# A change to a kernel

A Trainium2 kernel in Tile. Each change is traced through the code before it is run; then its result is given, and at the end why.

## The inputs

From the reference program:

~~~python
kernel_name = 'mk_gps_d4_gnn_r16_1f8160'
~~~

The reference program's inputs, by name, type and shape:

~~~text
x: float32 [3125, 256]
src: int32 [50000]
dst: int32 [50000]
edge_weight: float32 [50000]
L0_gnn_W: float32 [256, 256]
L0_gnn_att_src: float32 [4, 64]
L0_gnn_att_dst: float32 [4, 64]
L0_gnn_bias: float32 [256]
L0_gnn_gamma: float32 [256]
L0_gnn_beta: float32 [256]
L0_mix_w_qkv: float32 [256, 768]
L0_mix_b_qkv: float32 [768]
L0_mix_kln_g: float32 [32]
L0_mix_kln_b: float32 [32]
L0_mix_vln_g: float32 [32]
L0_mix_vln_b: float32 [32]
L0_mix_w1: float32 [256, 256]
L0_mix_b1: float32 [256]
L0_mix_w2: float32 [256, 256]
L0_mix_b2: float32 [256]
L0_ffn_gate_w: float32 [256, 8]
L0_ffn_gate_b: float32 [8]
L0_ffn_W1: float32 [8, 256, 512]
L0_ffn_b1: float32 [8, 512]
L0_ffn_W2: float32 [8, 512, 256]
L0_ffn_b2: float32 [8, 256]
L1_gnn_c1_w1: float32 [256, 256]
L1_gnn_c1_b1: float32 [256]
L1_gnn_c1_w2: float32 [256, 256]
L1_gnn_c1_b2: float32 [256]
L1_gnn_c1_g: float32 [256]
L1_gnn_c1_b: float32 [256]
L1_gnn_bn1_g: float32 [256]
L1_gnn_bn1_b: float32 [256]
L1_gnn_c2_w1: float32 [256, 256]
L1_gnn_c2_b1: float32 [256]
L1_gnn_c2_w2: float32 [256, 256]
L1_gnn_c2_b2: float32 [256]
L1_gnn_c2_g: float32 [256]
L1_gnn_c2_b: float32 [256]
L1_gnn_bn2_g: float32 [256]
L1_gnn_bn2_b: float32 [256]
L1_mix_W_qkv: float32 [256, 384]
L1_mix_W_out: float32 [128, 256]
L1_mix_b_out: float32 [256]
L1_ffn_Wg: float32 [256, 8]
L1_ffn_bg: float32 [8]
L1_ffn_bias: float32 [8]
L1_ffn_W1: float32 [8, 256, 512]
L1_ffn_b1: float32 [8, 512]
L1_ffn_W2: float32 [8, 512, 256]
L1_ffn_b2: float32 [8, 256]
L2_gnn_W: float32 [256, 256]
L2_gnn_att_src: float32 [8, 32]
L2_gnn_att_dst: float32 [8, 32]
L2_gnn_bias: float32 [256]
L2_gnn_gamma: float32 [256]
L2_gnn_beta: float32 [256]
L2_mix_W_qkv: float32 [256, 768]
L2_mix_b_qkv: float32 [768]
L2_mix_W_out: float32 [256, 256]
L2_mix_b_out: float32 [256]
L2_ffn_attention_mask: float32 [8, 1, 1, 256]
L2_ffn_wr: float32 [256, 1]
L2_ffn_br: float32 [1]
L2_ffn_w1: float32 [256, 1024]
L2_ffn_b1: float32 [1024]
L2_ffn_w2: float32 [1024, 256]
L2_ffn_b2: float32 [256]
L3_gnn_W1: float32 [256, 512]
L3_gnn_b1: float32 [512]
L3_gnn_W2: float32 [512, 512]
L3_gnn_b2: float32 [512]
L3_gnn_W3: float32 [512, 256]
L3_gnn_b3: float32 [256]
L3_mix_wq: float32 [256, 256]
L3_mix_wk: float32 [256, 256]
L3_mix_wv: float32 [256, 256]
L3_mix_wo: float32 [256, 256]
L3_mix_bo: float32 [256]
L3_mix_ln_k_g: float32 [64]
L3_mix_ln_k_b: float32 [64]
L3_mix_ln_v_g: float32 [64]
L3_mix_ln_v_b: float32 [64]
L3_ffn_Wr: float32 [256, 8]
L3_ffn_br: float32 [8]
L3_ffn_ln_g: float32 [8, 256]
L3_ffn_ln_b: float32 [8, 256]
L3_ffn_W1: float32 [8, 256, 1024]
L3_ffn_b1: float32 [8, 1024]
L3_ffn_W2: float32 [8, 1024, 256]
L3_ffn_b2: float32 [8, 256]
~~~

## The kernel

This version passes the check below. Parts that the changes do not touch are left out, as marked.

~~~python
import math
from contextlib import ExitStack
import concourse.bass as bass
import concourse.tile as tile
from concourse import bass_isa, mybir
from concourse._compat import with_exitstack
from concourse.masks import make_identity
F32 = mybir.dt.float32
BF16 = mybir.dt.bfloat16
I32 = mybir.dt.int32
AF = mybir.ActivationFunctionType
ALU = mybir.AluOpType
AX = mybir.AxisListType
ET = mybir.EngineType
PSUM = bass.MemoryType.PSUM
DRAM = bass.MemoryType.DRAM
P = 128
N = 3125
D = 256
NB = 25
NP = NB * P
LAST = N - (NB - 1) * P
BB = 5
E = 50000
EP, EC = 125, 400
NC = 391
NS = 416
G = 4
NE = 8
ES = 56
DX = D + 4
# ... lines 32 to 34 left out
LOW = -1e30
QS = NS // 4
RS = 16
NR = 40
# ... lines 39 to 46 left out
def bc(ap, shape):
    idx, full = [], []
    own = list(ap.shape)
    for n in shape:
        if n is None:
            idx.append(slice(None))
            full.append(own.pop(0))
        else:
            idx.append(None)
            full.append(n)
    assert not own
    return ap[tuple(idx)].to_broadcast(full)
class Net:
    def __init__(self, ctx, tc, a, out):
# ... lines 61 to 63 left out
        self.dram = ctx.enter_context(tc.tile_pool(name="dram", bufs=1, space=DRAM))
        self.ident = c.tile([P, P], F32, name="ident")
        make_identity(nc, self.ident)
        self.cols = c.tile([P, P], F32, name="cols")
        nc.gpsimd.iota(self.cols, pattern=[[1, P]], base=0, channel_multiplier=0,
                       allow_small_or_imprecise_dtypes=True)
        self.row = c.tile([P, 1], F32, name="row")
        nc.gpsimd.iota(self.row, pattern=[[0, 1]], base=0, channel_multiplier=1,
                       allow_small_or_imprecise_dtypes=True)
        self.before = c.tile([P, P], F32, name="before")
        nc.vector.tensor_scalar(self.before, self.cols, self.row, None, op0=ALU.is_lt)
        self.earlier = c.tile([P, P], F32, name="earlier")
        nc.vector.tensor_scalar(self.earlier, self.cols, self.row, None, op0=ALU.is_gt)
        self.real = c.tile([P, 1], F32, name="real")
        nc.vector.tensor_scalar(self.real, self.row, float(LAST), None, op0=ALU.is_lt)
        self.low = c.tile([P, NE, NE], F32, name="low")
        nc.gpsimd.iota(self.low, pattern=[[1, NE], [-1, NE]], base=0, channel_multiplier=0,
                       allow_small_or_imprecise_dtypes=True)
        nc.vector.tensor_scalar(self.low, self.low, 0.0, None, op0=ALU.is_gt)
        self.first = c.tile([P, NE], F32, name="first")
        nc.gpsimd.iota(self.first, pattern=[[NP, NE]], base=1, channel_multiplier=0,
                       allow_small_or_imprecise_dtypes=True)
        self.ones = c.tile([P, P], F32, name="ones")
# ... lines 87 to 94 left out
        nc.gpsimd.iota(self.goes, pattern=[[P, NB], [NP, 2]], base=0, channel_multiplier=1,
                       allow_small_or_imprecise_dtypes=True)
# ... lines 97 to 100 left out
    def pool(self, name, bufs, space=None, side=None):
        more = {} if space is None else dict(space=space)
        return self.tc.tile_pool(name=name, bufs=bufs, side=side, reuse_waits="tile", **more)
# ... lines 104 to 113 left out
    def rows(self, pool, name):
        w = self.a[name]
        n = w.shape[-1]
        t = pool.tile([P, n], F32, name=name + "_rows")
        self.nc.sync.dma_start(t, bass.AP(tensor=w.tensor, offset=w.offset, ap=[[0, P], [1, n]]))
        return t
    def edges(self):
        nc, tc, c = self.nc, self.tc, self.ec
        self.src = c.tile([P, NS], I32, name="src")
        self.dl = c.tile([P, NS], F32, name="dl")
        self.ew = c.tile([P, NS], F32, name="ew")
        self.blk = c.tile([1, NS], I32, name="blk")
        self.gathers = c.tile([1, 1], I32, name="gathers")
# ... lines 127 to 136 stand in the diff
            nc.sync.dma_start(dst, self.a["dst"])
            nxt = p.tile([EP, EC], I32, name="nxt")
# ... lines 139 to 142 left out
            srcs = p.tile([EP, EC], I32, name="srcs")
            nc.sync.dma_start(srcs, self.a["src"])
            ws = p.tile([EP, EC], F32, name="ws")
# ... lines 146 to 176 left out
        with self.pool("slot", 1, side="right") as p, self.pool("slot_ps", 1, PSUM) as ps:
            fl = p.tile([1, 2, NC], F32, name="fl")
# ... lines 179 to 225 left out
            for i in range(4):
                nc.gpsimd.indirect_dma_start(out=got[:, i, :], out_offset=None, in_=lv,
                                             in_offset=bass.IndirectOffsetOnAxis(ap=chunk[:, i:i + 1], axis=0))
            rows = p.tile([n, 3, 4, P], F32, name="rows")
# ... lines 230 to 248 left out
            for j, out in enumerate((self.src, self.dl, self.ew)):
                q = ps.tile([P, NS], F32, name="tr", bufs=2)
                for i in range(4):
                    nc.tensor.transpose(q[:, i * n:(i + 1) * n], rows[:, j, i, :], self.ident[:n, :n])
                nc.vector.tensor_copy(out, q)
            q = ps.tile([1, NS], F32, name="bt")
            for i in range(4):
                nc.tensor.matmul(q[:, i * n:(i + 1) * n], b[:, i:i + 1], self.ident[:n, :n], start=True, stop=True)
            nc.vector.tensor_copy(self.blk, q)
            self.runs(rows[:, 1], b)
# ... lines 259 to 265 stand in the diff
            nc.vector.tensor_scalar(after, dl, float(P), None, op0=ALU.is_ge)
            ends = p.tile([n, 2, 4], F32, name="ends")
            v = p.tile([n, 4, P], F32, name="v")
            nc.vector.scalar_tensor_tensor(v, before, 1000.0, dl, op0=ALU.mult, op1=ALU.add)
            nc.vector.tensor_reduce(ends[:, 0], v, axis=AX.X, op=ALU.min)
# ... lines 271 to 276 stand in the diff
            d = p.tile([n, 4, P], F32, name="d")
            nc.vector.memset(d[:, :, 0:1], 1.0)
            nc.vector.tensor_tensor(d[:, :, 1:], dl[:, :, 1:], dl[:, :, :P - 1], ALU.is_gt)
# ... lines 280 to 294 stand in the diff
            fl = p.tile([P, 2, NS], F32, name="fl2")
            for j in range(2):
                q = ps.tile([P, NS], F32, name="fl", bufs=2)
                for i in range(4):
                    nc.tensor.matmul(q[:, i * n:(i + 1) * n], wide[:, j, i, :], self.ident[:n, :n],
                                     start=True, stop=True)
                nc.scalar.copy(fl[:, j, :], q)
            first, last = fl[:NE, 0, :], fl[:NE, 1, :]
            nc.vector.memset(self.links, 1.0)
            nc.vector.tensor_tensor(self.links[:, 1, 1:], first[:, 1:], last[:, :NS - 1], ALU.not_equal)
# ... lines 305 to 335 stand in the diff
                self.pool("so_ps", 1, PSUM) as ps:
            di = p.tile([EP, EC], I32, name="di")
# ... lines 338 to 345 left out
            for b in range(nk):
                oh = p2.tile([EP, EC], F32, name="oh")
                nc.vector.tensor_scalar(oh, key, float(b), None, op0=ALU.is_equal, op1=ALU.add,
                                        accum_out=cnt[:, b:b + 1])
            after = p.tile([P, P], F32, name="after")
# ... lines 351 to 354 left out
            all_ = p.tile([P, nk], F32, name="all")
            nc.vector.tensor_copy(all_, q[:, 0, :])
            zero = p.tile([P, EC], F32, name="zero")
# ... lines 358 to 363 left out
            at = p.tile([EP, EC], F32, name="at")
            nc.vector.memset(at, 0.0)
            for b in range(nk):
                oh = p2.tile([EP, EC], F32, name="oh")
# ... lines 368 to 397 left out
        self.nc.scalar.activation(out, x, AF.Identity, bias=off[:, i:i + 1], scale=rs[:, i:i + 1])
# ... lines 399 to 406 left out
    def tok(self, q, xT, t, w, cols=slice(None), bias=None):
        nc, nk = self.nc, w.shape[1]
        if bias is not None:
            nc.tensor.matmul(q, self.ones3, bias, start=True, stop=False)
        for k in range(nk):
            nc.tensor.matmul(q, xT[:, k, t * P:(t + 1) * P], w[:, k, cols],
                             start=(k == 0 and bias is None), stop=(k == nk - 1))
    def three(self, row, out, left, parts, name):
        nc = self.nc
        for k in range(3):
            v = left if k else row
            nc.vector.tensor_copy(parts[:, k, :], v)
            if k < 2:
                nc.vector.tensor_tensor(left, v, parts[:, k, :], ALU.subtract)
        d = self.dram.tile(list(parts.shape), BF16, name=name)
        nc.sync.dma_start(d, parts)
        nc.sync.dma_start(out, d.rearrange("o k f -> (o k) f"))
        return out
# ... lines 425 to 436 left out
    def feat(self, q, xT, s, n, w, f0, more=()):
# ... lines 438 to 441 left out
    def norm_group(self, p, ps, b, keep_xn=False, each=None, turn=True):
# ... lines 443 to 457 left out
    def norm_x(self, ps=None, **how):
# ... lines 459 to 470 left out
    def one_hot(self, pool, g, cols=None, **more):
        oh = pool.tile([P, G, P], F32, name="oh", **more)
# ... lines 473 to 476 left out
        at = agg.rearrange("p t w -> p (t w)")[:, bass.ds(self.block_of(t, ET.DVE) * w, w)]
# ... lines 478 to 481 left out
    def gather_sum(self, pool, ps, table, w, agg, weighted=False, ahead=7, steps=None, cols=None):
# ... lines 483 to 485 left out
        for g in range(NS // G):
# ... lines 487 to 489 left out
                    m = pool.tile([P, n, w], F32, name="msg", bufs=ahead)
                self.gather(m[:, j % n, :], table, g * G + j)
                msg.append(m[:, j % n, :])
            if weighted and cols is not None:
                for j in range(G):
                    nc.scalar.mul(msg[j], msg[j], self.ew[:, g * G + j:g * G + j + 1])
                oh = self.one_hot(pool, g, cols, bufs=3)
            elif weighted:
                oh = pool.tile([P, G, P], F32, name="oh", bufs=3)
# ... lines 499 to 502 left out
            else:
                oh = self.one_hot(pool, g)
# ... lines 505 to 511 left out
    def sum_group(self, ps, oh, msg, w):
        n = 512 // w or 1
        out = []
        for j in range(G):
            if j % n == 0:
                q = ps.tile([P, 512], F32, name="g", bufs=4)
            r = q[:, (j % n) * w:(j % n + 1) * w]
# ... lines 519 to 525 stand in the diff
        M = nh * H
        lo, hi = ((self.lo_rows, self.hi_rows), (self.lo2_rows, self.hi2_rows))[kk - 1]
        rows = self.dram.tile([H, NS, P], F32, name=f"terms{H}")
        BG, LG = 1, 2
        tab = self.dram.tile([NP, H], F32, name=f"tab{H}")
        nc.sync.dma_start(tab.rearrange("(t p) h -> p t h", p=P), al)
        with self.pool("st", 1) as p, self.pool("st2", 2) as p2, \
# ... lines 533 to 546 left out
            dl = self.dl[:, 3 * QS:]
# ... lines 548 to 550 left out
            own = p.tile([P, 1], I32, name="own")
# ... lines 552 to 555 left out
            mine = p.tile([P, 1], F32, name="mine")
            nc.vector.tensor_copy(mine, own)
            head = p.tile([P, 1], F32, name="head")
# ... lines 559 to 572 left out
            def look_up(g):
                lw, hw = wide(lo, g, P, "lw"), wide(hi, g, M, "hw")
                oh = p2.tile([P, kk, G * P], BF16, name="ohl")
# ... lines 576 to 583 left out
            def select(g, hw, q):
                pr = p2.tile([P, G * P], F32, name="pr")
                picked = nc.vector.scalar_tensor_tensor(pr[:M], hw[:M], mine[:M], q[:M], op0=ALU.is_equal,
                                                        op1=ALU.mult)
                q3 = ps.tile([H, G * P], F32, name="q3")
                nc.tensor.matmul(q3, pick[:M], pr[:M], start=True, stop=True)
                if g % BG == 0:
                    self._out = p2.tile([H, BG * G * P], F32, name="outr")
                nc.scalar.copy(self._out[:, (g % BG) * G * P:(g % BG + 1) * G * P], q3)
                if g % BG == BG - 1:
# ... lines 594 to 600 stand in the diff
                part = ase[:, i * QS:(i + 1) * QS, :]
                if i < 3:
                    nc.sync.dma_start(v, rows[:, i * QS:(i + 1) * QS].rearrange("h t e -> t h e"))
                    nc.vector.tensor_tensor(v, v, bc(pen[:, i], [None, H, None]), ALU.add)
                else:
                    nc.vector.tensor_tensor(part, part, bc(far[:, 0], [None, None, H]), ALU.add)
                for h0 in range(0, H, 4):
                    q = ps.tile([P, 512], F32, name="tr")
                    for h in range(4):
                        if i < 3:
                            nc.tensor.transpose(q[:, h * QS:(h + 1) * QS], v[:, h0 + h, :], self.ident[:QS, :QS])
                        else:
                            nc.tensor.transpose(q[:QS, h * P:(h + 1) * P], part[:, :, h0 + h], self.ident)
                    if i < 3:
                        nc.scalar.copy(part[:, :, h0:h0 + 4], q[:, :4 * QS].rearrange("p (h t) -> p t h", h=4))
                    else:
# ... lines 617 to 625 stand in the diff
            for g in range(ng + 1):
                if g < ng:
# ... lines 628 to 630 left out
                done = g * G
                for i in range(2):
                    if (i + 1) * QS <= done - 3 * G < (i + 1) * QS + G:
                        scan(i)
                if g == (ng - 12 if H > 4 else ng):
                    with tc.issue_after(picked.ins):
# ... lines 637 to 709 stand in the diff
        state = {}
        heads = agg[:, :, :D].rearrange("p t (h c) -> p t h c", h=H)
        with ExitStack() as own:
            steps = side(own)
            msgs = own.enter_context(self.pool("msgs", 5))
            ps = own.enter_context(self.pool("gat_ps", 1, PSUM))
# ... lines 716 to 725 stand in the diff
                for j in range(n):
                    at = self.block_of(t0 + j, ET.Activation) * (6 * H)
                    nc.scalar.copy(rows[:, j, :], dmf[:, bass.ds(at, 6 * H)])
                state["pd", k] = pd, ohT, rows
            def look(k, i):
                pd, ohT, rows = state["pd", k]
                for j in range(i * G, (i + 1) * G):
                    nc.tensor.matmul(pd[:, j].rearrange("p s h k -> p (s h k)"), ohT[:, j, :], rows[:, j, :],
                                     start=True, stop=True)
            def weights(k):
                t0, n = k * Z * G, Z * G
# ... lines 737 to 746 stand in the diff
            def fetch(g):
                msg = msgs.tile([P, G, W], F32, name="msg")
                for j in range(G):
                    self.gather(msg[:, j, :D], htab, g * G + j)
                state["msg", g] = msg
            def scale(g):
                msg = state["msg", g]
# ... lines 754 to 762 stand in the diff
                out = []
                for j in range(G):
                    q = ps.tile([P, 512], F32, name="g", bufs=2)[:, :W]
                    nc.tensor.matmul(q, oh[:, j, :], msg[:, j, :], start=True, stop=True)
# ... lines 767 to 770 left out
            look(0, 1)
            weights(0)
# ... lines 773 to 783 stand in the diff
                    k = g // Z
                    if g % Z == 0:
# ... lines 786 to 796 left out
                    next(steps, None)
                if g < ng and during is not None:
# ... lines 799 to 824 stand in the diff
            for i in range(BB):
                nc.scalar.activation(o[:, i, :], o[:, i, :], AF.Identity, bias=off[:, i:i + 1], scale=rs[:, i:i + 1])
            between()
            nc.vector.tensor_tensor(o, o, bc(gamma, [None, BB, None]), ALU.mult)
            between()
            nc.vector.tensor_tensor(self.x[:, s], self.x[:, s], o, ALU.add)
            between()
            if then is not None:
# ... lines 833 to 845 left out
        nc.vector.tensor_reduce(m, v, axis=AX.X, op=ALU.add)
# ... lines 847 to 857 left out
    def through(self, pool, ps, wT, bd, w, own=False):
# ... lines 859 to 874 left out
    def key_values(self, mw, mp, ps, w, bias, gb, hc, bd, nb=BB):
# ... lines 876 to 886 left out
        zero = mw.tile([1, D], F32, name="zero")
# ... lines 888 to 929 left out
        nc.vector.tensor_scalar(nbv, bv, float(N), None, op0=ALU.mult)
# ... lines 931 to 945 left out
        mp = own.enter_context(self.pool("mix2", 2))
        mz = own.enter_context(self.pool("mix1", 1))
        ps = own.enter_context(self.pool("mix_ps", 2, PSUM))
        pre = "L0_mix_"
        w = self.weight(mw, pre + "w_qkv")
        bias = self.row_of_three(mw, pre + "b_kv")
# ... lines 952 to 988 left out
        pre = "L1_mix_"
# ... lines 990 to 1030 left out
    def mix2(self, mw, own):
        nc, tc = self.nc, self.tc
        mp = own.enter_context(self.pool("mix2", 2))
        mz = own.enter_context(self.pool("mix1", 1))
        ps = own.enter_context(self.pool("mix_ps", 2, PSUM))
        pre = "L2_mix_"
        w, wo = self.weight(mw, pre + "W_qkv"), self.weight(mw, pre + "W_out")
        bias, bq, bv = self.row_of_three(mw, pre + "b_qkv"), self.plain(mw, pre + "b_q"), self.plain(mw, pre + "b_v")
        fr = mw.tile([P, NB, 2], F32, name="fr")
        def steps():
            self.add_rows(mz, "L2_gnn_beta", pre + "b_out")
            self.centre(mz, w[:, :, :512], D)
            self.centre(mz, bias[0:1, None, :512], D)
            q = ps.tile([P, 512], F32, name="mm")
            for k in range(2):
# ... lines 1046 to 1059 stand in the diff
            for t in range(NB):
                n = LAST if t == NB - 1 else P
                q = ps.tile([P, 512], F32, name="mm")
                self.tok(q, self.xT, t, w, slice(0, 512), bias=bias3[:, :512])
                qk = mp.tile([P, 2, D], F32, name="qk")
                s2 = mp.tile([P, 2], F32, name="s2")
                for s in range(2):
                    nc.scalar.activation(qk[:, s, :], q[:, s * D:(s + 1) * D], AF.Square, accum_out=s2[:, s:s + 1])
# ... lines 1068 to 1111 left out
            for k in range(2):
# ... lines 1113 to 1115 left out
                nc.scalar.copy(vo[:, k, :], q)
            q = ps.tile([P, 512], F32, name="mm")[0:1, :D]
            for j in range(2):
                nc.tensor.matmul(q, bv[:, j:j + 1], wo[:, j, :], start=(j == 0), stop=(j == 1))
            bo = mz.tile([3, D], F32, name="bo")
            nc.scalar.copy(bo[0:1], q)
            parts = room().bitcast(BF16)[:, :3 * D].rearrange("o (k f) -> o k f", k=3)
# ... lines 1123 to 1129 stand in the diff
                    nc.scalar.activation(q2[:, k, :n], q, AF.Square, bias=bq[:, k:k + 1])
                yield
                for i in range(n // P):
                    t = s // P + i
                    q = ps.tile([P, 512], F32, name="mm")
                    self.tok(q[:, :D], q2, i, ko)
                    self.tok(q[:, D:], self.xT, t, vo, bias=bo3)
# ... lines 1137 to 1141 left out
    def mix3(self, mw, own, ps):
        tc = self.tc
        mp = own.enter_context(self.pool("mix2", 2))
        mz = own.enter_context(self.pool("mix1", 1))
        pre = "L3_mix_"
# ... lines 1147 to 1166 left out
        parts = pool.tile([P, 3, f], BF16, name="sp3")
# ... lines 1168 to 1174 left out
    def mixture(self, whole, mark, pre, names, kind, gate, gate_b, H, act, twice=False, affine=None):
# ... lines 1176 to 1188 left out
        def begin(own, ps=None):
# ... lines 1190 to 1249 left out
            at = r.tile([P, BB, 2], F32, name="at")
            last = r.tile([P, BB], F32, name="last")
            nc.vector.tensor_reduce(last, pos, axis=AX.X, op=ALU.max)
            both = r.tile([P, BB], F32, name="both")
# ... lines 1254 to 1287 left out
                zero = p.tile([P, NE], F32, name="zero")
# ... lines 1289 to 1309 left out
                q = few.tile([P, ES], F32, name="own")
                nc.tensor.matmul(q, self.ones[0:1, :], place, start=True, stop=True)
                own, void = (p.tile([P, ES], F32, name=n) for n in ("own", "void"))
# ... lines 1313 to 1411 left out
        nc.vector.tensor_reduce(m, lg, axis=AX.X, op=ALU.max)
# ... lines 1413 to 1419 left out
        nc.vector.tensor_reduce(s, e, axis=AX.X, op=ALU.add)
        if guard:
            none = pool.tile([P, nb], F32, name="none")
# ... lines 1423 to 1428 left out
        other, own = bc(v, [None, None, n, None]), bc(v, [None, None, None, n])
# ... lines 1430 to 1436 left out
        nc.vector.tensor_reduce(sel, gt, axis=AX.X, op=ALU.add)
# ... lines 1438 to 1451 left out
                zeros = pool.tile([P, DX], F32, name="zeros")
# ... lines 1453 to 1480 left out
        pre = f"L1_gnn_c{i}_"
        w1, w2 = self.weight(pool, pre + "w1"), self.weight(pool, pre + "w2")
        b1, b2 = self.three_of(pool, pre + "b1"), self.plain(pool, pre + "b2")
        g, be = self.plain(pool, pre + "g"), self.plain(pool, pre + "b")
        tab = self.dram.tile([NP, D], F32, name=pre + "tab")
        agg = pool.tile([P, NB, D], F32, name="agg")
# ... lines 1487 to 1533 left out
            self.rooms = c.tile([P, NR, 2 * NB], BF16, name="rooms")
# ... lines 1535 to 1592 left out
        for t0, n in units:
# ... lines 1594 to 1621 left out
        pre = "L2_ffn_"
        p = whole.enter_context(self.pool("kept", 1, side="right"))
        lp = whole.enter_context(self.pool("kept2", 2, side="right"))
        ps = whole.enter_context(self.pool("kept_ps", 4, PSUM))
# ... lines 1626 to 1656 left out
                junk = lp.tile([P, D], F32, name="junk")
# ... lines 1658 to 1679 left out
                base = r.tile([P, 1], I32, name="base")
# ... lines 1681 to 1712 left out
                both = r.tile([P, 2, NB], F32, name="both")
# ... lines 1714 to 1750 left out
        junk = p.tile([P, NS], F32, name="junk")
# ... lines 1752 to 1754 left out
        nc.vector.tensor_scalar(diag, self.ident, col, None, op0=ALU.mult)
# ... lines 1756 to 1766 left out
        zero = p.tile([P, NB], F32, name="zero")
# ... lines 1768 to 1778 left out
        nc.vector.tensor_reduce(blk, le, axis=AX.X, op=ALU.add)
        for of, to in ((start, s), (first[:, :NB], f), (first[:, 1:], e)):
# ... lines 1781 to 1783 left out
        nc.vector.scalar_tensor_tensor(s, s, float(RS), f, op0=ALU.mult, op1=ALU.add)
        nc.vector.tensor_tensor(slots, e, s, ALU.subtract)
        nc.vector.tensor_scalar(s, s, float(NS), None, op0=ALU.min)
# ... lines 1787 to 1794 left out
        W = NR * RS
        n = RB * RS
        M = NB * n
        at, slots = (p.tile(s, t, name=x) for s, t, x in (([1, NR], I32, "at"), ([P, NR], F32, "slots")))
        ident, ones, less = (p.tile([P, P], BF16, name=x) for x in ("identb", "onesb", "lessb"))
# ... lines 1800 to 1876 left out
    def counts(self, p, ps, cols):
# ... lines 1878 to 1890 left out
        for u in range(NR):
            T = p.tile([P, NB, P], BF16, name="T", bufs=2)
# ... lines 1893 to 1935 left out
            def three(v, *to):
                for k, t in enumerate(to):
                    nc.scalar.copy(t, v)
                    if k < 2:
                        nc.vector.tensor_tensor(v, v, t, ALU.subtract)
# ... lines 1941 to 2117 left out
    def layer3(self):
        nc, tc = self.nc, self.tc
        with ExitStack() as whole:
            begin, route, rest = self.mixture(whole, 2, "L3_ffn_", ("W1", "b1", "W2", "b2"), "again", "L3_ffn_Wr",
# ... lines 2122 to 2131 left out
            with cmp.Else():
                self.dense3(begin, route)
            yield
            rest()
    def store(self):
        nc = self.nc
        o = self.out
# ... lines 2139 to 2145 stand in the diff
        self.long, self.short, self.names = long, short, names
    def tile(self, shape, dtype, name, **more):
        long = name in self.names or name.startswith("L")
        return (self.long if long else self.short).tile(shape, dtype, name=name, **more)
@with_exitstack
def tile_gps(ctx: ExitStack, tc: tile.TileContext, a: dict, out: bass.AP):
    net = Net(ctx, tc, a, out)
    net.deg = net.c.tile([P, NB], F32, name="deg")
    with net.pool("edges", 1) as net.ec:
        with net.pool("xT", 1) as net.xp:
            net.xT = net.xp.tile([P, 2, NP], F32, name="xT")
            last = net.layer3()
# ... lines 2158 to 2222 left out
~~~

## The check

Each version is built for the chip and then run in the instruction-level simulator with its race detector on. The run must end, and the outputs must be finite and agree with the reference within bounds. A version can fail by a data race, a semaphore race, a deadlock, NaN or inf, wrong values, a read of memory that it has not written, or a refusal by the build. The simulator fills memory that was never written with NaN and refuses most reads of bytes that still belong to an earlier tile. Tile gives a tile its slot at its first write; tiles of one tag take their slots in the order in which the code first writes them, while other ready work may be reordered; a deadlock over slots is found when the kernel is built. The race detector takes semaphore waits and drains, with what follows from them, as order. Queue order serves between TensorE's matmuls and transposes, except in the row-tile case below; on another engine it does not order a compute instruction's write after an earlier compute instruction's read, whatever the distance. It also counts as data races, when nothing orders them, two engines on one PSUM bank and 32-partition quadrant, reads included; two matmuls from different row tiles of one tiling mode into one bank and quadrant; and two Pool instructions in which different Q7 cores both read or both write the same 16 partitions, the cores being counted from each operand's start partition. A wait on an engine's compute instruction covers its earlier compute instructions. Most reads of SBUF or PSUM bytes last written under another tensor's name are refused, padding included.

## Change 1, to the kernel above

~~~diff
--- before.py
+++ after.py
@@ -127,10 +127,10 @@
         self.counted = self.dram.tile([NP, NB * P], BF16, name="counted")
         self.dl_rows, self.lo_rows, self.hi_rows, self.lo2_rows, self.hi2_rows = (
             self.dram.tile([NS, P], BF16, name=n) for n in ("dl_rows", "lo_rows", "hi_rows", "lo2_rows", "hi2_rows"))
-        self.marks = self.rc.tile([QS, 3, 4, P], F32, name="marks")
+        self.marks = self.rc.tile([QS, 2, 4, P], F32, name="marks")
+        self.sides = self.rc.tile([QS, 2, 4, P], BF16, name="sides")
         self.links = self.rc.tile([NE, 2, NS], F32, name="links")
-        self.last = self.rc.tile([P, NB], I32, name="last")
-        self.none = self.rc.tile([P, NB], F32, name="none")
+        self.islast = self.rc.tile([P, NS], BF16, name="islast")
         listed = self.dram.tile([NC * P, 4], F32, name="listed")
         with self.pool("edge", 1, side="right") as p:
             dst = p.tile([EP, EC], I32, name="dst")
@@ -259,7 +259,8 @@
     def runs(self, dl, b):
         nc, tc, n = self.nc, self.tc, QS
         with self.pool("run", 1, side="right") as p, self.pool("run_ps", 1, PSUM) as ps:
-            reset, pen, later = (self.marks[:, i] for i in range(3))
+            reset, pen = (self.marks[:, i] for i in range(2))
+            later, earlier = (self.sides[:, i] for i in range(2))
             before = p.tile([n, 4, P], F32, name="before")
             nc.vector.tensor_scalar(before, dl, 0.0, None, op0=ALU.is_lt)
             after = p.tile([n, 4, P], F32, name="after")
@@ -271,6 +272,8 @@
             nc.vector.tensor_tensor(later, v, bc(ends[:, 0], [None, None, P]), ALU.is_gt)
             nc.vector.scalar_tensor_tensor(v, after, -1000.0, dl, op0=ALU.mult, op1=ALU.add)
             nc.vector.tensor_reduce(ends[:, 1], v, axis=AX.X, op=ALU.max)
+            nc.vector.tensor_tensor(earlier, v, bc(ends[:, 1], [None, None, P]), ALU.is_lt)
+            nc.vector.tensor_scalar(earlier, earlier, LOW, None, op0=ALU.mult)
             nc.vector.tensor_tensor(before, before, after, ALU.add)
             nc.vector.tensor_scalar(pen, before, LOW, None, op0=ALU.mult)
             nc.vector.tensor_scalar(later, later, LOW, None, op0=ALU.mult)
@@ -280,15 +283,8 @@
             nc.vector.tensor_tensor(v, d, before, ALU.is_gt)
             nc.vector.memset(v[:, :, 0:1], 1.0)
             nc.vector.tensor_scalar(reset, v, LOW, None, op0=ALU.mult)
-            g = p.tile([n, 4, P], F32, name="g")
             b128 = p.tile([n, 4], F32, name="b128")
             nc.vector.tensor_scalar(b128, b, float(P), None, op0=ALU.mult)
-            nc.vector.tensor_tensor(g, dl, bc(b128, [None, None, P]), ALU.add)
-            nc.vector.tensor_scalar(before, before, 1.0, -1e6, op0=ALU.min, op1=ALU.mult)
-            nc.vector.tensor_tensor(g, g, before, ALU.add)
-            nc.vector.tensor_scalar(g, g, -1.0, None, op0=ALU.max)
-            table = self.dram.tile([NS, P], F32, name="nodes")
-            nc.sync.dma_start(table.rearrange("(k t) e -> t k e", k=4), g)
             nc.vector.tensor_tensor(ends, ends, bc(b128, [None, 2, None]), ALU.add)
             wide = p.tile([n, 2, 4, P], F32, name="wide")
             nc.vector.tensor_copy(wide, bc(ends, [None, None, None, P]))
@@ -305,31 +301,20 @@
             nc.vector.tensor_tensor(self.links[:, 0, 1:], first[:, 1:], last[:, 1:], ALU.not_equal)
             nc.vector.tensor_tensor(self.links[:, 0, :], self.links[:, 0, :], self.links[:, 1, :], ALU.max)
             nc.vector.tensor_scalar(self.links, self.links, LOW, None, op0=ALU.mult)
-            node = p.tile([P, NB], F32, name="node")
-            nc.gpsimd.iota(node, pattern=[[P, NB]], base=0, channel_multiplier=1, allow_small_or_imprecise_dtypes=True)
-            k = p.tile([P, NB], F32, name="k")
-            for t in range(NB):
-                junk = p.tile([P, NS], F32, name="junk", bufs=2)
-                nc.vector.tensor_scalar(junk, fl[:, 0, :], node[:, t:t + 1], None, op0=ALU.is_le, op1=ALU.add,
-                                        accum_out=k[:, t:t + 1])
-            nc.vector.tensor_scalar(k, k, -1.0, 0.0, op0=ALU.add, op1=ALU.max)
-            ki = p.tile([P, NB], I32, name="ki")
-            nc.vector.tensor_copy(ki, k)
-            at = p.tile([P, NB, P], F32, name="at")
-            for t in range(NB):
-                nc.gpsimd.indirect_dma_start(out=at[:, t, :], out_offset=None, in_=table,
-                                             in_offset=bass.IndirectOffsetOnAxis(ap=ki[:, t:t + 1], axis=0))
-            places = p.tile([P, P], F32, name="places")
-            nc.vector.tensor_scalar(places, self.cols, 1.0, None, op0=ALU.add)
-            for t in range(NB):
-                nc.vector.scalar_tensor_tensor(at[:, t, :], at[:, t, :], node[:, t:t + 1], places,
-                                               op0=ALU.is_equal, op1=ALU.mult)
-            e = p.tile([P, NB], F32, name="e")
-            nc.vector.tensor_reduce(e, at, axis=AX.X, op=ALU.max)
-            nc.vector.tensor_scalar(self.none, e, 0.0, LOW, op0=ALU.is_equal, op1=ALU.mult)
-            nc.vector.tensor_scalar(e, e, -1.0, 0.0, op0=ALU.add, op1=ALU.max)
-            nc.vector.scalar_tensor_tensor(e, k, float(P), e, op0=ALU.mult, op1=ALU.add)
-            nc.vector.tensor_copy(self.last, e)
+            ends_here = p.tile([1, NS], F32, name="ends_here")
+            nc.vector.memset(ends_here[:, NS - 1:], 1.0)
+            nc.vector.tensor_scalar(ends_here[:, :NS - 1], self.links[0:1, 1, 1:], 0.0, None, op0=ALU.is_lt)
+            q = ps.tile([n, 4], F32, name="eh")
+            for i in range(4):
+                nc.tensor.matmul(q[:, i:i + 1], ends_here[:, i * n:(i + 1) * n], self.ones[0:1, 0:1],
+                                 start=True, stop=True)
+            nc.vector.tensor_copy(v[:, :, :P - 1], d[:, :, 1:])
+            nc.vector.tensor_copy(v[:, :, P - 1], q)
+            nc.vector.tensor_tensor(v, v, before, ALU.is_gt)
+            q = ps.tile([P, NS], F32, name="fl", bufs=2)
+            for i in range(4):
+                nc.tensor.transpose(q[:, i * n:(i + 1) * n], v[:, i, :], self.ident[:n, :n])
+            nc.vector.tensor_copy(self.islast, q)
     def sort_by(self, rec, nk, what, to):
         nc, tc = self.nc, self.tc
         with self.pool("so", 1) as p, self.pool("so2", 2) as p2, \
@@ -519,7 +504,7 @@
             self.summed = self.nc.tensor.matmul(r, oh[:, j, :], msg[j], start=True, stop=True)
             out.append(r)
         return out
-    def source_terms(self, pool, al, H, ase, segm):
+    def source_terms(self, pool, al, H, ase, mxe):
         nc, tc = self.nc, self.tc
         kk = 2 if H > 4 else 1
         nh = (NB + kk - 1) // kk
@@ -594,7 +579,13 @@
                     s, n = g // BG * BG * G, (g % BG + 1) * G
                     nc.sync.dma_start(rows[:, s:s + n].rearrange("h t e -> h (t e)"), self._out[:, :n * P])
                 return picked
-            reset, pen, later = (self.marks[:, i] for i in range(3))
+            reset, pen = (self.marks[:, i] for i in range(2))
+            later, earlier = (self.sides[:, i] for i in range(2))
+            behind = self.marks.rearrange("t i j e -> t (i j e)")
+            between = p.tile([H, NS], F32, name="between")
+            nc.vector.memset(between[:, NS - 1:], LOW)
+            nc.vector.tensor_tensor(between[:, :NS - 1], self.links[:H, 0, :NS - 1], self.links[:H, 1, 1:], ALU.add)
+            begs = p.tile([H, NS], F32, name="begs")
             vals, ends = {}, p.tile([H, NS], F32, name="ends")
             def scan(i):
                 v = p.tile([QS, H, P], F32, name=f"v{i}")
@@ -617,9 +608,15 @@
                         nc.scalar.copy(v[:, h0:h0 + 4, :], q[:QS].rearrange("t (h e) -> t h e", h=4))
                 for h in range(H):
                     nc.vector.tensor_tensor_scan(v[:, h, :], reset[:, i], v[:, h, :], LOW, ALU.add, ALU.max)
-                q = ps.tile([H, QS], F32, name="ce", bufs=1)
-                nc.tensor.transpose(q, v[:, :, P - 1], self.ident[:QS, :QS])
-                nc.vector.tensor_copy(ends[:, i * QS:(i + 1) * QS], q)
+                for h in range(H):
+                    at = i * P + 1
+                    nc.vector.tensor_tensor_scan(v[:, h, ::-1], behind[:, at:at + P][:, ::-1], v[:, h, ::-1], LOW,
+                                                 ALU.add, ALU.max)
+                q = ps.tile([H, 2, QS], F32, name="ce", bufs=1)
+                nc.tensor.transpose(q[:, 0], v[:, :, P - 1], self.ident[:QS, :QS])
+                nc.tensor.transpose(q[:, 1], v[:, :, 0], self.ident[:QS, :QS])
+                nc.vector.tensor_copy(ends[:, i * QS:(i + 1) * QS], q[:, 0])
+                nc.vector.tensor_copy(begs[:, i * QS:(i + 1) * QS], q[:, 1])
                 vals[i] = v
             held = {}
             ng = 3 * QS // G
@@ -637,73 +634,73 @@
                         scan(3)
             scan(2)
             nc.vector.tensor_tensor_scan(ends, self.links[:H, 0, :], ends, LOW, ALU.add, ALU.max)
-            over = p.tile([H, NS], F32, name="over")
-            nc.vector.memset(over[:, 0:1], LOW)
-            nc.vector.tensor_tensor(over[:, 1:], ends[:, :NS - 1], self.links[:H, 1, 1:], ALU.add)
-            q = ps.tile([QS, 4, H], F32, name="ov", bufs=1)
+            nc.vector.tensor_tensor_scan(begs[:, ::-1], between[:, ::-1], begs[:, ::-1], LOW, ALU.add, ALU.max)
+            over = p.tile([H, 2, NS], F32, name="over")
+            nc.vector.memset(over[:, 0, 0:1], LOW)
+            nc.vector.memset(over[:, 1, NS - 1:], LOW)
+            nc.vector.tensor_tensor(over[:, 0, 1:], ends[:, :NS - 1], self.links[:H, 1, 1:], ALU.add)
+            nc.vector.tensor_tensor(over[:, 1, :NS - 1], begs[:, 1:], self.links[:H, 1, 1:], ALU.add)
+            q = ps.tile([QS, 4, 2, H], F32, name="ov", bufs=1)
             for i in range(4):
-                nc.tensor.transpose(q[:, i, :], over[:, i * QS:(i + 1) * QS], self.ident[:H, :H])
-            ov = p.tile([QS, 4, H], F32, name="ovs")
+                for j in range(2):
+                    nc.tensor.transpose(q[:, i, j, :], over[:, j, i * QS:(i + 1) * QS], self.ident[:H, :H])
+            ov = p.tile([QS, 4, 2, H], F32, name="ovs")
             nc.vector.tensor_copy(ov, q)
             for i in range(4):
-                r = p.tile([QS, P, H], F32, name="r", bufs=8 // H)
-                for h in range(H):
-                    nc.vector.scalar_tensor_tensor(r[:, :, h], later[:, i], ov[:, i, h:h + 1], vals[i][:, h, :],
-                                                   op0=ALU.add, op1=ALU.max)
-                nc.sync.dma_start(segm[i * QS * P:(i + 1) * QS * P].rearrange("(t e) h -> t (e h)", e=P),
-                                  r.rearrange("t e h -> t (e h)"))
+                v = vals[i]
+                for h0 in range(0, H, 4):
+                    q = ps.tile([P, 512], F32, name="tr")
+                    for h in range(h0, h0 + 4):
+                        for j, mark in enumerate((later, earlier)):
+                            nc.vector.scalar_tensor_tensor(v[:, h, :], mark[:, i], ov[:, i, j, h:h + 1], v[:, h, :],
+                                                           op0=ALU.add, op1=ALU.max)
+                        nc.tensor.transpose(q[:, (h - h0) * QS:(h - h0 + 1) * QS], v[:, h, :], self.ident[:QS, :QS])
+                    nc.scalar.copy(mxe[:, i * QS:(i + 1) * QS, h0:h0 + 4],
+                                   q[:, :4 * QS].rearrange("p (h t) -> p t h", h=4))
     def gat(self, pool, pre, H, tiny, side, deg=None, after=None, during=None):
         nc, tc = self.nc, self.tc
         C = D // H
-        W = D + H + (deg is not None)
+        W = D + 2 * H + 1
         wd = self.a[pre + "W"]
+        htab = self.dram.tile([NP, D], F32, name=pre + "htab")
+        agg = pool.tile([P, NB, W], F32, name="agg")
+        al = pool.tile([P, 2, NB, H], F32, name="al")
+        both = pool.tile([P, NS, 2, H], F32, name="ase")
+        begin = ExitStack()
+        pool, whole = begin.enter_context(self.pool("head", 1)), pool
         w = pool.tile([P, 2, D + 2 * H], F32, name=pre + "W")
         nc.sync.dma_start(w[:, :, :D], wd.rearrange("(k p) f -> p k f", p=P))
         att = [self.rows(pool, pre + "att_src"), self.rows(pool, pre + "att_dst")]
-        bias, gamma = self.rows(pool, pre + "bias"), self.rows(pool, pre + "gamma")
+        bias = pool.tile([1, D + 2 * H], F32, name="bias")
+        nc.vector.memset(bias[:, D:], 0.0)
+        nc.sync.dma_start(bias[:, :D], self.a[pre + "bias"])
         for s in range(2):
             pr = pool.tile([P, 2, D], F32, name="pr", bufs=1)
             nc.vector.tensor_tensor(pr, w[:, :, :D], bc(att[s], [None, 2, None]), ALU.mult)
             nc.vector.tensor_reduce(w[:, :, D + s * H:D + (s + 1) * H], pr.rearrange("p t (h c) -> p t h c", h=H),
                                     axis=AX.X, op=ALU.add)
-        htab = self.dram.tile([NP, D], F32, name=pre + "htab")
-        segm = self.dram.tile([NS * P, H], F32, name=pre + "segm")
-        agg = pool.tile([P, NB, W], F32, name="agg")
-        al = pool.tile([P, 2, NB, H], F32, name="al")
-        ase = pool.tile([P, NS, H], F32, name="ase")
         with self.pool("gat_ps", 3, PSUM) as ps:
             for b in range(0, NB, BB):
                 for t in range(b, b + BB):
                     q = ps.tile([P, 512], F32, name="mm")[:, :D + 2 * H]
-                    self.tok(q, self.xT, t, w)
+                    nc.tensor.matmul(q, self.ones[0:1, :P], bias, start=True, stop=False)
+                    for k in range(2):
+                        nc.tensor.matmul(q, self.xT[:, k, t * P:(t + 1) * P], w[:, k, :], start=False, stop=(k == 1))
                     nc.scalar.copy(agg[:, t, :D], q[:, :D])
                     nc.vector.tensor_copy(al[:, :, t, :], q[:, D:].rearrange("p (s h) -> p s h", s=2))
                 nc.sync.dma_start(htab[b * P:(b + BB) * P].rearrange("(t p) f -> p t f", p=P), agg[:, b:b + BB, :D])
-        self.source_terms(pool, al[:, 0], H, ase, segm)
-        mx = pool.tile([P, NB, H], F32, name="mx")
-        for t in range(NB):
-            nc.gpsimd.indirect_dma_start(out=mx[:, t, :], out_offset=None, in_=segm,
-                                         in_offset=bass.IndirectOffsetOnAxis(ap=self.last[:, t:t + 1], axis=0))
-        nc.vector.tensor_tensor(mx, mx, bc(self.none, [None, None, H]), ALU.add)
-        nc.vector.tensor_tensor(mx, mx, al[:, 0], ALU.max)
+                nc.gpsimd.memset(agg[:, b:b + BB, :], 0.0)
+        begin.close()
+        pool = whole
         dm3 = pool.tile([P, NB, 2, H, 3], BF16, name="dm3")
-        ws = pool.tile([P, NB, H], F32, name="ws")
-        once = ExitStack()
-        op = once.enter_context(self.pool("once", 1))
-        dm = op.tile([P, NB, 2, H], F32, name="dm")
-        nc.vector.tensor_copy(dm[:, :, 0, :], al[:, 1])
-        nc.vector.tensor_tensor(mx, mx, al[:, 1], ALU.add)
-        nc.vector.scalar_tensor_tensor(dm[:, :, 1, :], mx, 0.2, mx, op0=ALU.mult, op1=ALU.max)
-        left = op.tile([P, NB, 2, H], F32, name="left")
-        for i in range(3):
-            v = left if i else dm
-            nc.vector.tensor_copy(dm3[..., i], v)
-            if i < 2:
-                nc.vector.tensor_tensor(left, v, dm3[..., i], ALU.subtract)
-        nc.vector.tensor_tensor(ws, al[:, 0], al[:, 1], ALU.add)
-        nc.vector.scalar_tensor_tensor(ws, ws, 0.2, ws, op0=ALU.mult, op1=ALU.max)
-        nc.vector.tensor_tensor(ws, ws, dm[:, :, 1, :], ALU.subtract)
-        once.close()
+        with self.pool("once", 1) as op:
+            left = op.tile([P, NB, 2, H], F32, name="left")
+            nc.vector.tensor_copy(left, al.rearrange("p s t h -> p t s h"))
+            for i in range(3):
+                nc.vector.tensor_copy(dm3[..., i], left)
+                if i < 2:
+                    nc.vector.tensor_tensor(left, left, dm3[..., i], ALU.subtract)
+        self.source_terms(pool, al[:, 0], H, both[:, :, 0, :], both[:, :, 1, :])
         dmf = dm3.rearrange("p t s h k -> p (t s h k)")
         Z = 2
         ng = NS // G
@@ -716,10 +713,10 @@
             pds = [ps.tile([P, Z * G, 2, H, 3], F32, name=f"pd{i}") for i in range(2)]
             def terms(k):
                 t0, n = k * Z * G, Z * G
-                dr = pool.tile([P, n, P], BF16, name="dr")
+                dr = pool.tile([P, n, P], BF16, name="dr", bufs=1)
                 rows = self.dl_rows[t0:t0 + n]
                 nc.sync.dma_start(dr, bass.AP(tensor=rows.tensor, offset=rows.offset, ap=[[0, P], [P, n], [1, P]]))
-                ohT = pool.tile([P, n, P], BF16, name="ohT")
+                ohT = pool.tile([P, n, P], BF16, name="ohT", bufs=1)
                 nc.vector.tensor_scalar(ohT, dr, self.row, None, op0=ALU.is_equal)
                 pd = pds[k % 2]
                 rows = pool.tile([P, n, 6 * H], BF16, name="stage")
@@ -737,10 +734,13 @@
                 pd4 = state.pop(("pd", k))[0]
                 pd = pool.tile([P, n, 2, H], F32, name="pds")
                 nc.vector.tensor_reduce(pd, pd4, axis=AX.X, op=ALU.add)
+                mine = both[:, t0:t0 + n]
+                nc.vector.tensor_tensor(mine[:, :, 1, :], mine[:, :, 1, :], pd[:, :, 0, :], ALU.max)
+                zs = pool.tile([P, n, 2, H], F32, name="zs")
+                nc.vector.tensor_tensor(zs, mine, bc(pd[:, :, 1, :], [None, None, 2, None]), ALU.add)
+                nc.vector.scalar_tensor_tensor(zs, zs, 0.2, zs, op0=ALU.mult, op1=ALU.max)
                 z = pool.tile([P, n, H], F32, name="z")
-                nc.vector.tensor_tensor(z, ase[:, t0:t0 + n, :], pd[:, :, 0, :], ALU.add)
-                nc.vector.scalar_tensor_tensor(z, z, 0.2, z, op0=ALU.mult, op1=ALU.max)
-                nc.vector.tensor_tensor(z, z, pd[:, :, 1, :], ALU.subtract)
+                nc.vector.tensor_tensor(z, zs[:, :, 0, :], zs[:, :, 1, :], ALU.subtract)
                 al_ = pool.tile([P, n, H], F32, name="alpha")
                 nc.scalar.activation(al_, z, AF.Exp)
                 state["w", k] = al_
@@ -754,9 +754,10 @@
                 al_ = state["w", g // Z][:, (g % Z) * G:(g % Z + 1) * G, :]
                 mh = msg[:, :, :D].rearrange("p j (h c) -> p j h c", h=H)
                 nc.vector.tensor_tensor(mh, mh, bc(al_, [None, None, None, C]), ALU.mult)
-                nc.vector.tensor_copy(msg[:, :, D:D + H], al_)
-                if deg is not None:
-                    nc.vector.memset(msg[:, :, D + H:], 1.0)
+                nc.scalar.copy(msg[:, :, D:D + H], al_)
+                nc.vector.tensor_tensor(msg[:, :, D + H:D + 2 * H], both[:, g * G:(g + 1) * G, 1, :],
+                                        bc(self.islast[:, g * G:(g + 1) * G], [None, None, H]), ALU.mult)
+                nc.vector.memset(msg[:, :, D + 2 * H:], 1.0)
                 state["oh", g] = self.one_hot(pool, g)
             def sums(g):
                 oh, msg = state.pop(("oh", g)), state.pop(("msg", g))
@@ -773,11 +774,6 @@
             terms(1)
             look(1, 0)
             look(1, 1)
-            nc.scalar.activation(ws, ws, AF.Exp)
-            nc.vector.tensor_tensor(heads, heads, bc(ws, [None, None, None, C]), ALU.mult)
-            nc.vector.tensor_copy(agg[:, :, D:D + H], ws)
-            if deg is not None:
-                nc.vector.memset(agg[:, :, D + H:], 0.0)
             for g in range(ng + 1):
                 if g < ng:
                     fetch(g)
@@ -799,26 +795,55 @@
                     during(g)
             for _ in steps:
                 pass
+        room = both.rearrange("p t s h -> p (t s h)")
+        slots = 4 if H > 4 else 2
+        own = room[:, :slots * BB * D].rearrange("p (k t f) -> p k t f", k=slots, f=D)
+        at = slots * BB * D
+        m, part, ws = (room[:, at + i * NB * H:at + (i + 1) * NB * H].rearrange("p (t h) -> p t h", h=H)
+                       for i in range(3))
+        at += 3 * NB * H
+        gamma, none = room[:, at:at + D], room[:, at + D:at + D + NB]
+        g = self.a[pre + "gamma"]
+        nc.sync.dma_start(gamma, bass.AP(tensor=g.tensor, offset=g.offset, ap=[[0, P], [1, D]]))
         if deg is not None:
-            nc.vector.tensor_copy(deg, agg[:, :, D + H])
+            nc.vector.tensor_copy(deg, agg[:, :, D + 2 * H])
+        nc.vector.tensor_scalar(none, agg[:, :, D + 2 * H], 1.0, -1.0, op0=ALU.min, op1=ALU.add)
+        nc.vector.tensor_tensor(m, al[:, 0], bc(none, [None, None, H]), ALU.mult)
+        nc.vector.tensor_tensor(m, agg[:, :, D + H:D + 2 * H], m, ALU.subtract)
+        nc.vector.tensor_tensor(m, m, al[:, 1], ALU.add)
+        nc.vector.scalar_tensor_tensor(m, m, 0.2, m, op0=ALU.mult, op1=ALU.max)
+        nc.vector.tensor_tensor(ws, al[:, 0], al[:, 1], ALU.add)
+        nc.vector.scalar_tensor_tensor(ws, ws, 0.2, ws, op0=ALU.mult, op1=ALU.max)
+        nc.vector.tensor_tensor(ws, ws, m, ALU.subtract)
+        nc.scalar.activation(ws, ws, AF.Exp)
         if tiny:
-            nc.vector.tensor_scalar(ws, agg[:, :, D:D + H], tiny, None, op0=ALU.add)
-            nc.vector.reciprocal(ws, ws)
+            nc.vector.scalar_tensor_tensor(part, agg[:, :, D:D + H], tiny, ws, op0=ALU.add, op1=ALU.add)
         else:
-            nc.vector.reciprocal(ws, agg[:, :, D:D + H])
+            nc.vector.tensor_tensor(part, agg[:, :, D:D + H], ws, ALU.add)
+        nc.vector.reciprocal(part, part)
+        nc.vector.tensor_tensor(ws, ws, part, ALU.mult)
+        self.gat_end(pool, agg, heads, htab, H, own, part, ws, gamma, after)
+    def gat_end(self, pool, agg, heads, htab, H, rooms, part, ws, gamma, after):
+        nc = self.nc
+        C = D // H
         then, between = after() if after is not None else (None, None)
         between = between or (lambda: None)
         for b in range(0, NB, BB):
             s = slice(b, b + BB)
-            if H > 4 or b < 2 * BB:
-                nc.vector.tensor_tensor(heads[:, s], heads[:, s], bc(ws[:, s], [None, None, None, C]), ALU.mult)
-            else:
-                for t in range(b, b + BB):
-                    for h in range(H):
-                        nc.scalar.mul(heads[:, t, h, :], heads[:, t, h, :], ws[:, t, h:h + 1])
+            own = rooms[:, b // BB % rooms.shape[1]]
+            nc.sync.dma_start(own, htab[b * P:(b + BB) * P].rearrange("(t p) f -> p t f", p=P))
+            oh = own.rearrange("p t (h c) -> p t h c", h=H)
+            few = BB if H == 4 else 2
+            for t in range(few):
+                for h in range(H):
+                    nc.scalar.mul(oh[:, t, h, :], oh[:, t, h, :], ws[:, b + t, h:h + 1])
+            if few < BB:
+                nc.vector.tensor_tensor(oh[:, few:], oh[:, few:], bc(ws[:, b + few:b + BB], [None, None, None, C]),
+                                        ALU.mult)
+            nc.vector.tensor_tensor(heads[:, s], heads[:, s], bc(part[:, s], [None, None, None, C]), ALU.mult)
             o = agg[:, s, :D]
             between()
-            nc.vector.tensor_tensor(o, o, bc(bias, [None, BB, None]), ALU.add)
+            nc.vector.tensor_tensor(o, o, own, ALU.add)
             mv, rs = self.stats(pool, lambda i: agg[:, b + i, :D], BB, "gat")
             off = pool.tile([P, BB], F32, name="off")
             nc.vector.scalar_tensor_tensor(off, mv[:, :, 0], -1.0, rs, op0=ALU.mult, op1=ALU.mult)
@@ -1046,14 +1071,14 @@
                 nc.tensor.matmul(q[:, k:k + 1], bias[0:1, k * P:(k + 1) * P], self.ones[0:1, 0:1], start=True, stop=True)
             nc.vector.tensor_copy(bq, q[:, :2])
             def room():
-                return mp.tile([P, 2, 512], F32, name="q2")[0:1].rearrange("o k f -> o (k f)")
+                return mp.tile([P, 2, 512], F32, name="q2", bufs=1)[0:1].rearrange("o k f -> o (k f)")
             bias3 = bias.bitcast(BF16)
+            zero = mz.tile([1, 512], F32, name="zero")
             for f, n in ((0, 512), (512, 256)):
                 parts = room().bitcast(BF16)[:, :3 * n].rearrange("o (k f) -> o k f", k=3)
-                self.three(bias[0:1, f:f + n], bias3[:, f:f + n], room()[:, :n], parts, f"qkv_b3_{f}")
+                self.three(bias[0:1, f:f + n], bias3[:, f:f + n], zero[:, :n], parts, f"qkv_b3_{f}")
             yield
             acc = ps.tile([P, 2, D], F32, name="acc", bufs=1)
-            zero = mz.tile([1, 512], F32, name="zero")
             nc.vector.memset(zero, 0.0)
             nc.tensor.matmul(acc.rearrange("p k f -> p (k f)"), self.ones[0:1, :], zero, start=True, stop=False)
             tot = ps.tile([1, D], F32, name="tot", bufs=1)
@@ -1123,7 +1148,7 @@
             bo3 = self.three(bo[0:1], bo.bitcast(BF16)[:, :D], room()[:, :D], parts, "out_b3")
             yield
             for s, n in SUPER:
-                q2 = mp.tile([P, 2, 512], F32, name="q2")
+                q2 = mp.tile([P, 2, 512], F32, name="q2", bufs=1)
                 for k in range(2):
                     q = ps.tile([P, 512], F32, name="mm")[:, :n]
                     self.feat(q, self.xT, s, n, w, k * P)
@@ -2139,7 +2164,7 @@
         for b in range(0, NB - 1, 6):
             nc.sync.dma_start(o[b * P:(b + 6) * P].rearrange("(t p) f -> p t f", p=P), self.x[:, b:b + 6, :])
         nc.sync.dma_start(o[(NB - 1) * P:N], self.x[:LAST, NB - 1, :])
-GAT_ONE = ("agg", "al", "mx", "ase", "dm3", "ws", "zeros")
+GAT_ONE = ("agg", "al", "ase", "dm3", "zeros")
 CONV_ONE = ("agg",)
 class Pools:
     def __init__(self, long, short, names):
~~~

### Trace

1. The diff, hunk by hunk.
 - `edges`: `marks` goes from 3 to 2 planes. `sides` [104,2,4,128] BF16 and `islast` [128,416] BF16 are new. `last` and `none` go.
 - `runs`: `later` and `earlier` live in `sides`. The `nodes` table and its gathers go. New PSUM tag "eh", a new use of tag "fl", and `ends_here` appear.
 - `source_terms`: the argument `segm` becomes `mxe`. New tiles are `between` and `begs`. A reversed scan is added, and "ce", "over", "ov" and "ovs" widen. Results go through "tr" into `mxe`.
 - `gat`: `W` becomes D+2H+1, "ase" becomes [P,NS,2,H], a "head" pool is opened and closed, and own-node terms move to the end.
 - `terms`: "dr" and "ohT" get `bufs=1`. `weights` and `scale` use the running maximum.
 - `gat_end`: new, with `room` carved out of `both`.
 - `mix2`: tag "q2" gets `bufs=1` in `room()` and in the SUPER loop. The scratch for the qkv bias becomes `zero`.
 - `GAT_ONE`: "mx" and "ws" leave.

2. `marks` and the reversed scan. `behind` is [104, 2·4·128 = 1024]. For i=0 the slice is 1:129, for i=2 it is 257:385, and for i=3 it is 385:513. Does index 512 leave the tile? No: it is `pen[:, 0, 0]`, written by `tensor_scalar(pen, before, LOW, ...)`. It is the first step of the reversed scan, where it is added only to the initial `LOW`, so v[127] wins the maximum. For i<3 the last index is the next plane's `reset[0]`, which is LOW by `memset(v[:, :, 0:1], 1.0)`. Element e uses the reset of e+1, which is correct for a backwards segment maximum.

3. `between` holds `links[0][t] + links[1][t+1]` for t up to 414 and LOW at 415. The forward scan at t resets on links[0][t], which joins "block t is not all one run" with "t does not continue t-1". Going back, block t passes a value on from t+1 only if t is one run and t+1 continues t, and the two terms cover both. When both are LOW the sum is -2e30, finite. `over[:, 1, t] = begs[t+1] + links[1][t+1]`, with LOW at 415. Both halves of `over` are covered by memset plus add, so no unwritten byte is read.

4. `ends_here` in `runs`. Column 415 is memset and 0..414 come from `links[0:1, 1, 1:]`, already scaled by LOW, so `is_lt 0.0` marks a break. Four K=1 matmuls fill q[:, 0..3], each [104,1]. They share one bank, but nothing accumulates across them, and each has `start=True`. Clearing bits leaves data alone, as the Trainium skill's page on PSUM states. `v[:, :, P-1]` and q are both [104,4]. The final `islast` has 4·104 = 416 columns, all transposed. It closes.

5. PSUM sizes. "ce" is 2·104·4 = 832 bytes, "ov" at H=8 is 4·2·8·4 = 256 bytes, "tr" holds 4·104 = 416 fp32, and "eh" is 16 bytes. Each fits a 2 KiB bank. The complete tag list of `slot_ps` is left out, so its bank total cannot be formed.

6. `mxe` is `both[:, :, 1, :]`. Copies for i=0..3 and h0=0,4 cover columns 0..415 and every h. `ase` is `both[:, :, 0, :]`, filled in `scan` for i<3, and its last quarter as before. At g=0 `scale` reads `both[:, 0:4, 1, :]` after `weights(0)` has taken the maximum with `pd`. Every byte has a writer under the name "ase".

7. Does `room` overrun `both`? For H=8: 4·5·256 = 5120, plus 3·200, plus 256, plus 25 = 6001, against 416·16 = 6656. For H=4: 2560+300+281 = 3141, against 3328. Both fit. Each part is written before use: `gamma` by DMA, `none`, `m`, `ws` and `part` by VectorE, `own` by DMA from `htab`. All are regions of one tile, so Tile orders them.

8. The bias in `gat`. `bias[:, D:]` is memset and `[:, :D]` loaded, then a K=1 matmul with `start=True` is followed by two with `start=False`. The group is closed by k=1 before the next tile. The bias thus enters `htab`, and since the attention weights sum to nearly one it comes out once. Dropping the old addition is consistent. The shape of `self.a[pre + "bias"]` is set in lines left out.

9. Empty nodes in the ending: degree 0 gives `none` = -1, so m = 0 + al. Otherwise `none` = 0, and m is the run maximum carried by the single edge marked by `islast`, with the node's own al included from `pd`. The arithmetic is right.

10. "dr" and "ohT" with one slot. `terms(0)` is followed by `look(0, …)` before `terms(1)`, so `ohT` of k=0 is finished by its looks before the next first write. The loop's middle lines are left out, and nothing printed makes a cycle.

11. `mix2`, first use of `room()`. For f=0, `parts` is a q2 tile and `left` is `zero[:, :512]`. `three` writes `parts[:, 0]`, then `left`, so `zero` is written before it is read. It is later memset to 0.0 before the `acc` matmul. For f=512 the next `room()` waits for the previous `parts` DMA, which waits on nothing of the new tile. One slot is enough here.

12. `mix2`, second use. The lines are `parts = room().bitcast(BF16)[:, :3 * D]...` and then `bo3 = self.three(bo[0:1], ..., room()[:, :D], parts, "out_b3")`. Each `room()` call runs `mp.tile([P, 2, 512], F32, name="q2", bufs=1)`, giving tiles A (`parts`) and B (`left`) of one tag with one slot. Can they take turns?
   - k=0: `tensor_copy(parts[:, 0, :], v)` is A's first write, and A takes the slot.
   - k=0: `tensor_tensor(left, v, parts[:, 0, :], ALU.subtract)` is B's first write, and it needs the slot.
   - A is released only after all its accessors. These include this very subtraction, which reads `parts[:, 0, :]`, then the copies into `parts[:, 1, :]` and `parts[:, 2, :]`, and `dma_start(d, parts)`.
   - The subtraction therefore waits for A's release, and A's release waits for the subtraction.
   
   Before the change `mp` gave the tag two slots, so A and B coexisted. The diff moved only the qkv call to `zero` and leaves this call as context.

13. Could something between the two uses free it? `bufs=1` is explicit at both places that create "q2", the SUPER loop's included. `mp` is the plain pool `self.pool("mix2", 2)`. Reordering cannot help, because the cycle lies within one instruction's read and write. The closure `room` is still the one called on the printed line.

14. Weighing. The scans, the `room` carving and the new reads of `both` close. Unformed totals (SBUF with "ase" doubled, banks of `slot_ps`) leave a small chance of a build refusal. The one fault that follows from printed lines on every schedule is step 12: two live "q2" tiles in a single slot. The forecast is a slot deadlock, found when the kernel is built.

Verdict before the run: it deadlocks (chance of passing: 4 in 100).

### Result

The version deadlocked.

~~~text
DeadlockException: Deadlock detected!
Tile q2_43802 (needed by I-43804, InstTensorTensor from kernel.py::405) is waiting for a slot of tag 'q2' (without tag= or offset=, a tile's tag is its name) of pool 'mix2' (bufs=1); all of that tag's slots are held by q2_43801.
If the tiles on a line above must be live at the same time, raise bufs= for their tag or give some of them another tag.
  line 2244, in kernel: with _tile.TileContext(nc) as tc:
~~~

## Trying a fix

Step 12 of the trace found this fault. q2_43801, holding the only slot of tag 'q2' in pool 'mix2' (bufs=1), is its `parts`; q2_43802, wanted by the InstTensorTensor I-43804, is its `left`. The repair can supply scratch outside that tag, as the qkv call already has in `zero`.

~~~diff
--- before.py
+++ after.py
@@ -1146,5 +1146,5 @@
             nc.scalar.copy(bo[0:1], q)
             parts = room().bitcast(BF16)[:, :3 * D].rearrange("o (k f) -> o k f", k=3)
-            bo3 = self.three(bo[0:1], bo.bitcast(BF16)[:, :D], room()[:, :D], parts, "out_b3")
+            bo3 = self.three(bo[0:1], bo.bitcast(BF16)[:, :D], zero[:, :D], parts, "out_b3")
             yield
             for s, n in SUPER:
~~~

Each call of `three` then holds one "q2" tile, released after its copies and DMA, before the SUPER loop takes the slot. `zero` is [1, 512] and already allocated, so no space is added; `left` needs 256 columns and is written before it is read. The risk is a left-out line that still needs zeros in it afterwards or reuses its name, or a space or race fault that the deadlock hid. Both look less likely than a pass. Chance of passing: 84 in 100.

The patched version passed the check.

The pass confirms that one "q2" tile fewer in the `out_b3` call ends the deadlock, and that nothing it hid fails the check; the patched version was not run on a chip. The patch cures the fault and keeps the single slot. The message also names a higher `bufs` for "q2", but it would take back the single slot that the change set. What it gives up is small: `left` now shares `zero`, so its first write waits for the earlier uses of that tile. No other printed place needs the same mending.

## Why change 1 failed

The deciding rule comes from the check's text: a tile takes its slot at its first write, and a deadlock over slots is found when the kernel is built. One instruction that reads a tile and first writes another of the same tag needs two slots. Before the change, `mp` was opened with two and "q2" set no `bufs` of its own, so `parts` and `left` fitted together.

On a chip. The build stops while the instructions are being ordered, so no program exists and nothing reaches a chip.

The trace in hindsight. The forecast was right, and step 12 decided it; step 13 rightly rules out reordering. The pass of the patched version settles for the check the doubts of step 14 over SBUF with "ase" doubled and over the banks of `slot_ps`, and bears out the scans, `room` and `islast` of steps 2 to 9. Steps 5, 8 and 10 leaned partly on left-out lines: the tags of `slot_ps`, the shape of the bias, and the middle of the `gat` loop.

To carry over. When a change lowers `bufs` for a tag, check every place that creates its tiles, calls of a helper such as `room()` and unchanged context lines included, for more tiles that must be live at once than there are slots left. Two tiles meeting in one instruction is the plainest case; a tile that is still used after the first write of the next one, where that use depends on that write, is another.
